# A change to a kernel

A Trainium2 kernel in raw Bass. Each change is traced through the code before it is run; then its result is given, and at the end why.

## The inputs

From the reference program:

~~~python
kernel_name = 'mk_cond_resid_d1_seqx_r2_324d77'
_drawn_inputs = setup_inputs
def setup_inputs(seed: int=0):
    np.random.seed(seed)
    _w = jnp.asarray
    def _rec_inputs():
        import jax
        import jax.numpy as jnp
        _rk = jax.random.key(seed)
        x = 7.22e-05 + 1 * jax.random.normal(jax.random.fold_in(_rk, 1), (16, 512, 1024), jnp.float32)
        _lenS = 512 - jax.random.randint(jax.random.fold_in(_rk, 7), (16,), 0, max(1, 512 // 4) + 1, jnp.int32)
        _lenS2 = 512 - jax.random.randint(jax.random.fold_in(_rk, 8), (16,), 0, max(1, 512 // 4) + 1, jnp.int32)
        cond_2048 = jax.random.bernoulli(jax.random.fold_in(_rk, 11), 0.5063, (16, 1024)).astype(jnp.float32)
        return (x, cond_2048)
    x, cond_2048 = _rec_inputs()
    def _L0_cond_setup():
        import jax, jax.numpy as jnp
        import numpy as np
        NH = 8
        NEG = -1e+30
        key = jax.random.key(seed)
        k1, k2, k3, k4 = jax.random.split(key, 4)
        B, D, T = (4, 512, 1024)
        x = jax.random.normal(k1, (B, D, T), dtype=jnp.float32)
        mask = jax.random.randint(k2, (B, T), 0, 2).astype(jnp.float32)
        lim = float(np.sqrt(6.0 / (D + D)))
        Wq = jax.random.uniform(k3, (D, D), dtype=jnp.float32, minval=-lim, maxval=lim)
        Wo = jax.random.uniform(k4, (D, D), dtype=jnp.float32, minval=-lim, maxval=lim)
        return {'x': x, 'mask': mask, 'Wq': Wq, 'Wo': Wo}
    _L0_cond_all = _L0_cond_setup()
    _L0_cond_in = {k: v for k, v in _L0_cond_all.items() if k in ('Wq', 'Wo')}
    del _L0_cond_all
    return {'x': x, 'cond_2048': cond_2048, 'L0_cond_Wq': _L0_cond_in['Wq'], 'L0_cond_Wo': _L0_cond_in['Wo']}
def setup_inputs(seed=0):
    import zlib
    import numpy as np
    out = dict(_drawn_inputs(seed))
    spreads = {}
    factors = {}
    for name, (base, spread) in spreads.items():
        noise = np.random.default_rng([zlib.crc32(name.encode()), seed]).standard_normal(out[name].shape)
        drawn = base * np.exp(spread * noise) if base else spread * noise
        out[name] = jnp.asarray(drawn.astype(out[name].dtype))
    for name, factor in factors.items():
        out[name] = (out[name] * factor).astype(out[name].dtype)
    return out
~~~

## The kernel

This version passes the check below. Parts that the changes do not touch are left out, as marked.

~~~python
from contextlib import ExitStack
import concourse.bass as bass
from concourse import mybir
P = 128
F32 = mybir.dt.float32
F32R = mybir.dt.float32r
BF16 = mybir.dt.bfloat16
F16 = mybir.dt.float16
I32 = mybir.dt.int32
ALU = mybir.AluOpType
ACT = mybir.ActivationFunctionType
AX = mybir.AxisListType
HEADS = 8
DK = 64
PAIRS = HEADS // 2
NEG = -1e30
SLOTS = 4
OPA, OPB, OPY, OPX = range(4)
class Form:
    def __init__(self, name, NT, R, T, NP, NA, NC, keeps_q):
        self.name, self.NT, self.R, self.T = name, NT, R, T
        self.C = NT * R
        self.H = self.C // 2
        self.NTALL = -(-T // R)
        self.RL = T - R * (self.NTALL - 1)
        self.NTAIL = self.NTALL - NT
        self.NP, self.NA, self.NC = NP, NA, NC
        self.keeps_q = keeps_q
    def rows(self, k):
        return self.RL if k == self.NTALL - 1 else self.R
def misc_jobs(form, has_prev, has_next):
    NT = form.NT
    table = {(h, k): [] for h in range(HEADS) for k in range(NT)}
    outs, xts = out_steps(form), \
        [(3, 4), (4, 0), (4, 0), (4, 1), (4, 1)] if NT == 5 else \
        [(3, 4), (3, 4), (3, 5), (3, 5), (3, 6), (3, 6), (3, 7), (3, 7)]
    for h in range(HEADS):
        if h < HEADS - 1 or has_next:
            table[h, 0].append(("mT", h + 1))
        if h % 2 == 1 and (h < 7 or has_next):
            table[h, 0].append(("V", ((h + 1) // 2, 0)))
            table[h, 2].append(("V", ((h + 1) // 2, 1)))
        if h < 4 or has_next:
            table[h, 3 if h == 4 else 1].append(("proj", (h // 2 + 2, h % 2)))
        if h > 0 or has_prev:
            table[h, 2].append(("L", h - 1))
    if has_prev:
        for k, at in enumerate(outs):
            table[at].append(("out", k))
    if has_next:
        for k, at in enumerate(xts):
            table[at].append(("xT", k))
        table[5, 2].append(("xbar", 0))
        table[5, 4].append(("w", 0))
    for jobs in table.values():
        assert all(name not in TWO_PARTS for name, _ in jobs[:-2])
    return table
TWO_PARTS = ("proj", "out", "w")
def out_steps(form):
    return [(1, 2), (1, 3), (1, 4), (2, 0), (2, 2)] if form.NT == 5 else \
        [(0, 5), (0, 5), (0, 6), (0, 6), (0, 7), (0, 7), (1, 1), (1, 3)]
def pool_jobs(form, has_prev, has_next):
    NT, NTAIL = form.NT, form.NTAIL
    table = {(h, k): [] for h in range(HEADS) for k in range(NT)}
    steps = list(table)
    if has_next:
        for i in range(NTAIL):
            table[0, 1 + i].append(("gather", NT + i))
            table[6, 1 + i].append(("add_w", i))
            table[7, 1 + i].append(("scatter_tail", i))
        for i in range(NT):
            table[steps[3 * NT + i // 2]].append(("gather", i))
    if has_prev:
        for i, at in enumerate(out_steps(form)):
            table[steps[steps.index(at) + 2]].append(("scatter", i))
    return table
def vector_jobs(form, has_prev, has_next):
    table = {(h, k, a): [] for h in range(HEADS) for k in range(form.NT) for a in range(2)}
    for h in range(HEADS):
        if h > 0 or has_prev:
            for quarter, at in enumerate([(2, 1), (3, 0), (3, 1), (4, 0)]):
                table[(h, *at)].append(("reciprocal", quarter))
            table[h, 4, 1].append(("scale", 0))
    if has_next:
        table[2, 4, 0].append(("masks", 0))
        table[3, 3, 1].append(("zero_masked", 0))
        steps = [at for at in table if at >= (4, 1, 0)]
        for i in range(1, form.NTALL):
            table[steps[i - 1]].append(("sum_tokens", i))
    return table
def front_jobs(form):
    return ([("xT", k, -1) for k in range(form.NT)] + [("xbar", 0, -1), ("w", 0, -1)]
            + [("proj", (g, half), 0) for g in range(2) for half in range(2)]
            + [("V", (0, 0), 0), ("V", (0, 1), 0), ("mT", 0, 0)])
def tail_jobs(form):
    return [("L", -1, 0)] + [("out", k, 0) for k in range(form.NT)]
def with_banks(form):
    def give(jobs, start, two_back):
        out = []
        for i, (name, arg, back) in enumerate(jobs):
            out.append((name, arg, (start + i) % 2, two_back[-2]))
            two_back = [two_back[-1], (name, arg, back)]
        return out, two_back
    def give_table(table, start, two_back):
        steps = list(table)
        flat, two_back = give([(*job, 0) for at in steps for job in table[at]], start, two_back)
        flat = iter(flat)
        return {at: [next(flat) for _ in table[at]] for at in steps}, two_back
    def one_later(two_back):
        return [(name, arg, back - 1) for name, arg, back in two_back]
    def count(table):
        return sum(map(len, table.values()))
# ... lines 113 to 115 left out
    at = len(front)
# ... lines 117 to 120 left out
    last, end = give_table(tables[2], at, one_later(end))
    tail, _ = give(tail_jobs(form), at + count(tables[2]), one_later(end))
    return front, first, mid, last, tail
def at_least(eng, sem, value):
    if not isinstance(value, int) or value > 0:
        eng.wait_ge(sem, value)
def wait_alone(eng, sem, value, passed):
    if not isinstance(value, int) or value > 0:
        eng.wait_ge(sem, value)
        eng.sem_inc(passed, 1)
def attention_kernel(nc, x_rows, mask_t, wq, wqT, woT, out_rows, B, T, D):
    KD = D // P
    TT = T // P
    forms = [Form("small", 5, 116, T, 4, 2, 2, True), Form("full", 8, 128, T, 2, 1, 1, False)]
    SCALE = float(DK) ** -0.5
    with ExitStack() as ctx:
        def sb(name, shape, dt, stack=ctx):
            return stack.enter_context(nc.sbuf_tensor(name, shape, dt))
        def psum(name, shape, dt):
            return ctx.enter_context(nc.psum_tensor(name, shape, dt))
        def sem(name):
            return ctx.enter_context(nc.semaphore(name))
        ST = [psum(f"scores{i}", [P, 512], F32) for i in range(3)]
        MX = [psum(f"max_scores{i}", [P, 512], F32) for i in range(2)]
        CT = psum("ctx_psum", [P, 512], F32)
        MB = [psum(f"misc{i}", [P, 512], F32) for i in range(2)]
        wqT_sb = sb("wqT_sb", [P, KD, D], F32)
        woT_sb = sb("woT_sb", [P, KD, D], F32)
        G = sb("G", [P, KD, D], F32)
# ... lines 150 to 166 left out
        l_ready, out_ready = sem("l_ready"), sem("out_ready")
        exp_done, xT_kept, hi_done, v_kept = sem("exp_done"), sem("xT_kept"), sem("hi_done"), sem("v_kept")
        xbar_kept, w_kept, ct_kept, q_kept = sem("xbar_kept"), sem("w_kept"), sem("ct_kept"), sem("q_kept")
        mx_red, mcol_done, mrow_done, lo_done = sem("mx_red"), sem("mcol_done"), sem("mrow_done"), sem("lo_done")
        ctx_done, xv_done, xsum_step, mask_step = sem("ctx_done"), sem("xv_done"), sem("xsum_step"), sem("mask_step")
        out_step, out_done, rsum_done = sem("out_step"), sem("out_done"), sem("rsum_done")
        recip_step = sem("recip_step")
        pacc_step, idx_copied, tail_added = sem("pacc_step"), sem("idx_copied"), sem("tail_added")
        sp_passed, pool_passed = sem("sp_passed"), sem("pool_passed")
        dup = [sem(f"dup{i}") for i in range(SLOTS)]
        mrow_put = [sem(f"mrow_put{i}") for i in range(2)]
        gathered, gathered_tail = sem("gathered"), sem("gathered_tail")
        scattered, scattered_tail = sem("scattered"), sem("scattered_tail")
        tensors = [{} for _ in forms]
        for f, t in zip(forms, tensors):
            def keep(name, shape, dt, stack=ctx, t=t, f=f):
                t[name] = sb(f"{f.name}_{name}", shape, dt, stack)
# ... lines 184 to 201 left out
            def keep(name, shape, dt, stack=own, t=t, f=f):
                t[name] = sb(f"{f.name}_{name}", shape, dt, stack)
# ... lines 204 to 240 left out
        def run_batches(eng, form, plan, batch, tail):
            front, first, mid, last, tail_plan = plan
            batch(0, 0, first, False, True)
            batch(1, 1, mid, True, True)
            with eng.Fori(2, B - 2, 2) as b:
                batch(b, 0, mid, True, True)
                batch(b + 1, 1, mid, True, True)
            batch(B - 2, 0, mid, True, True)
            batch(B - 1, 1, last, True, False)
            tail(tail_plan)
        def either_form(eng, body):
            eng.wait_ge(pos_done, 2)
            n = eng.value_load(n_max_i[0:1, 0:1], min_val=0, max_val=T)
            with eng.If(n <= forms[0].C):
                body(forms[0], tensors[0], plans[0])
            with eng.Else():
                body(forms[1], tensors[1], plans[1])
        @block.sync
        def _(sp):
# ... lines 260 to 262 left out
            def body(f, t, plan):
                NT, R = f.NT, f.R
                def copy_operands(s, h):
                    slot, r0, stage = h % SLOTS, DK * (h % 2), (h // 2) % 2
                    hi = t["H"][r0:r0 + DK, stage, :]
                    lo = t["L"][r0:r0 + DK, stage, :]
                    wait_alone(sp, lo_done, s - h % 2 + 2, sp_passed)
                    wait_alone(sp, s_ready, 2 * NT * (s - SLOTS + 1), sp_passed)
                    for op, half, src in ((OPA, 0, hi), (OPA, 1, lo), (OPB, 0, hi), (OPB, 1, hi), (OPY, 0, hi),
                                          (OPX, 0, lo)):
                        sp.dma_start(t["ops"][DK * half:DK * half + DK, slot, op, :].bitcast(F32),
                                     src.bitcast(F32)).then_inc(dup[slot], 16)
                def put_max_row(s, h):
                    wait_alone(sp, mrow_done, s + 1, sp_passed)
                    sp.dma_start(t["ops"][DK:DK + 1, h % SLOTS, OPX, :].bitcast(F32).rearrange("o (k r) -> o k r", r=R),
                                 t["mrow"][:, h % 2, :].bitcast(F32)).then_inc(mrow_put[h % 2], 16)
# ... lines 279 to 282 left out
                put_max_row(0, 0)
                def batch(b, par, table, has_prev, has_next):
                    for h in range(HEADS):
                        s = HEADS * b + h
                        if h < HEADS - 1 or has_next:
                            put_max_row(s + 1, h + 1)
                        if h < HEADS - 3 or has_next:
                            copy_operands(s + 3, h + 3)
# ... lines 291 to 293 left out
        def _(pool):
            nc.gpsimd.memset(ident[:], 0.0).then_inc(consts_made, 1)
            nc.gpsimd.memset(tri[:], 1.0).then_inc(consts_made, 1)
            nc.gpsimd.memset(ones_b[:], 1.0).then_inc(consts_made, 1)
            nc.gpsimd.memset(ones64[:], 1.0).then_inc(consts_made, 1)
            nc.gpsimd.memset(meanT[:], 1.0 / T).then_inc(consts_made, 1)
            pool.wait_ge(consts_made, 5)
            nc.gpsimd.affine_select(out=ident[:], in_=ident[:], compare_op=ALU.not_equal, fill=1.0, base=0,
                                    pattern=[[-1, P]], channel_multiplier=1).then_inc(consts_made, 1)
            nc.gpsimd.affine_select(out=tri[:], in_=tri[:], compare_op=ALU.is_ge, fill=0.0, base=0,
                                    pattern=[[1, P]], channel_multiplier=-1).then_inc(consts_made, 1)
            nc.gpsimd.iota(tokid_i[:], pattern=[[P, TT], [0, B]], base=0, channel_multiplier=1).then_inc(iotas_made, 1)
            def body(f, t, plan):
                NT, R, NTALL, NTAIL = f.NT, f.R, f.NTALL, f.NTAIL
                nc.gpsimd.iota(t["tileno_i"][:], pattern=[[1, NTALL]], base=0, channel_multiplier=0).then_inc(iotas_made, 1)
                nc.gpsimd.iota(t["rowno_i"][:], pattern=[[1, R]], base=0, channel_multiplier=0).then_inc(iotas_made, 1)
                nc.gpsimd.iota(t["jidx_i"][:], pattern=[[R, NTALL]], base=0, channel_multiplier=1).then_inc(iotas_made, 1)
                nc.gpsimd.iota(t["boff_i"][:], pattern=[[T, B], [0, NTALL]], base=0, channel_multiplier=0).then_inc(iotas_made, 1)
                pool.wait_ge(idx_made, 1)
                def gather(b, par, k):
                    copies = 2 if NTAIL else 1
                    if k == NT:
                        at_least(pool, scattered_tail, 16 * NTAIL * (b - 1))
                        nc.gpsimd.tensor_copy(t["idx_cur"][:R, par, NT:], t["idx"][:R, b, NT:]).then_inc(idx_copied, 1)
                        wait_alone(pool, idx_copied, copies * b + 1, pool_passed)
                    if k == 0:
                        at_least(pool, scattered, 16 * NT * (b - 1))
                        nc.gpsimd.tensor_copy(t["idx_cur"][:R, par, :NT], t["idx"][:R, b, :NT]).then_inc(idx_copied, 1)
                        wait_alone(pool, idx_copied, copies * (b + 1), pool_passed)
                    r = f.rows(k)
                    nc.gpsimd.indirect_dma_start(
                        out=t["xg"][:r, par, k, :], out_offset=None, in_=x_rows,
                        in_offset=bass.IndirectOffsetOnAxis(ap=t["idx_cur"][:r, par, k:k + 1], axis=0),
                    ).then_inc(gathered if k < NT else gathered_tail, 16)
                def scatter(par, k, done):
                    r = f.rows(k)
                    nc.gpsimd.indirect_dma_start(
                        out=out_rows, in_=t["xg"][:r, par, k, :], in_offset=None,
                        out_offset=bass.IndirectOffsetOnAxis(ap=t["idx_cur"][:r, par, k:k + 1], axis=0),
                    ).then_inc(done, 16)
                def add_w(b, par, i):
                    if i == 0:
                        at_least(pool, w_kept, b + 1)
                        at_least(pool, xsum_step, (NTALL - 1) * (b + 1))
                    r, xk = f.rows(NT + i), t["xg"][:, par, NT + i, :]
                    nc.gpsimd.tensor_tensor(xk[:r], xk[:r], t["w"][:r, par, :], ALU.add).then_inc(tail_added, 1)
                def scatter_tail(b, par, i):
                    if i == 0:
                        wait_alone(pool, tail_added, NTAIL * (b + 1), pool_passed)
                    scatter(par, NT + i, scattered_tail)
                def job(name, arg, b, par):
                    if name == "scatter":
                        wait_alone(pool, out_done, NT * (b - 1) + arg + 1, pool_passed)
                        scatter(1 - par, arg, scattered)
                    elif name == "gather":
                        gather(b + 1, 1 - par, arg)
                    elif name == "add_w":
                        add_w(b + 1, 1 - par, arg)
                    elif name == "scatter_tail":
                        scatter_tail(b + 1, 1 - par, arg)
                def add_tile(s, h, k):
                    acc, p0 = t["Pacc"][:R, h % f.NA], (NT * h + k) % f.NP
                    if k == 1:
                        at_least(pool, l_ready, s - f.NA + 1)
                        other = t["Pt"][:R, (NT * h) % f.NP]
                    else:
                        pool.wait_ge(pacc_step, (NT - 1) * s + k - 1)
                        other = acc
                    pool.wait_ge(exp_done, 2 * (NT * s + k) + 2)
                    nc.gpsimd.tensor_tensor(acc, other, t["Pt"][:R, p0], ALU.add).then_inc(pacc_step, 1)
                for k in [*range(NT, NTALL), *range(NT)]:
                    gather(0, 0, k)
                for i in range(NTAIL):
                    add_w(0, 0, i)
                for i in range(NTAIL):
                    scatter_tail(0, 0, i)
                def batch(b, par, table, has_prev, has_next):
                    jobs = pool_jobs(f, has_prev, has_next)
                    for h in range(HEADS):
                        for k in range(NT):
                            if k > 0:
                                add_tile(HEADS * b + h, h, k)
                            for name, arg in jobs[h, k]:
                                job(name, arg, b, par)
                def tail(jobs):
                    for i in range(NT):
                        pool.wait_ge(out_done, NT * (B - 1) + i + 1)
                        scatter((B - 1) % 2, i, scattered)
                    pool.wait_ge(scattered, 16 * NT * B)
                    at_least(pool, scattered_tail, 16 * NTAIL * B)
                run_batches(pool, f, plan, batch, tail)
            either_form(pool, body)
        @block.scalar
        def _(act):
# ... lines 388 to 390 left out
            def body(f, t, plan):
                NT, R, C, H = f.NT, f.R, f.C, f.H
                def job(name, arg, bank, b, par):
                    if name == "xT":
                        act.wait_ge(xT_ready, NT * (b + 1) + arg + 1)
                        at_least(act, proj_ready, 2 * PAIRS * (b + 1))
                        nc.scalar.copy(t["xcT"][:, :, R * arg:R * arg + R],
                                       MB[bank][:, 0:KD * R].rearrange("p (c r) -> p c r", c=KD)).then_inc(xT_kept, 1)
                    elif name == "xbar":
                        act.wait_ge(xbar_ready, b + 2)
                        at_least(act, w_ready, b + 1)
                        nc.scalar.copy(t["xbarT"][:].rearrange("p k n -> p (k n)"), MB[bank][:, 0:KD * P]).then_inc(xbar_kept, 1)
                    elif name == "w":
                        act.wait_ge(w_ready, b + 2)
                        at_least(act, out_done, NT * b)
                        at_least(act, tail_added, f.NTAIL * b)
                        nc.scalar.copy(t["w"][:, 1 - par, :], MB[bank][:, 0:D]).then_inc(w_kept, 1)
                    elif name == "proj":
                        g, half = arg
                        p = PAIRS * b + g
                        act.wait_ge(proj_ready, 2 * p + half + 1)
                        at_least(act, lo_done, 2 * p - 2)
                        at_least(act, dup[(2 * g) % SLOTS], 96 * (2 * b + g // 2))
                        at_least(act, dup[(2 * g + 1) % SLOTS], 96 * (2 * b + g // 2))
                        at_least(act, v_ready, 2 * p - 2)
                        cols = slice(half * H, half * H + H)
                        q = MB[bank][:, 0:H]
                        if f.keeps_q:
                            nc.scalar.copy(t["Q"][:, g % 2, cols], q).then_inc(q_kept, 1)
                            act.wait_ge(q_kept, 2 * p + half + 1)
                            q = t["Q"][:, g % 2, cols]
                        nc.scalar.copy(t["H"][:, g % 2, cols], q).then_inc(hi_done, 1)
                    elif name == "V":
                        g, part = arg
                        p = PAIRS * b + g
                        n = min(4, NT - 4 * part)
                        act.wait_ge(v_ready, 2 * p + part + 1)
                        at_least(act, pv_done, NT * (2 * p - 2))
                        nc.scalar.copy(t["V"][:R, g % 2, 4 * part:4 * part + n, :],
                                       MB[bank][:R, 0:n * P].rearrange("r (k c) -> r k c", k=n)).then_inc(v_kept, 1)
                def keep_ctx(s, h):
                    act.wait_ge(pv_done, NT * (s + 1))
                    at_least(act, ctx_done, s)
                    nc.scalar.copy(t["ctxraw"][:], CT[:, 0:H]).then_inc(ct_kept, 1)
                for name, arg, bank, before in plan[0]:
                    job(name, arg, bank, 0 if name in ("proj", "V") else -1, 1)
                def batch(b, par, table, has_prev, has_next):
                    for h in range(HEADS):
                        s = HEADS * b + h
                        for k in range(NT):
                            if k == 1 and (h > 0 or has_prev):
                                keep_ctx(s - 1, h - 1)
                            n = NT * s + k
                            if h == 0 and k == 0:
                                act.wait_ge(mask_step, 3 * (b + 1))
                            at_least(act, pv_done, n - f.NP + 1)
                            ko, so = k - f.NP, s
                            while ko < 0:
                                ko, so = ko + NT, so - 1
                            at_least(act, pacc_step, (NT - 1) * so + max(ko, 1))
                            for half in range(2):
                                act.wait_ge(s_ready, 2 * n + half + 1)
                                nc.scalar.activation(t["Pt"][:R, (NT * h + k) % f.NP, half, :],
                                                     ST[(2 * (NT * h + k) + half) % 3][:R, 0:H], ACT.Exp,
                                                     bias=t["kbias"][:R, par, k:k + 1],
                                                     scale=SCALE).then_inc(exp_done, 1)
                            for name, arg, bank, before in table[h, k]:
                                job(name, arg, bank, b, par)
                def tail(jobs):
                    keep_ctx(HEADS * B - 1, HEADS - 1)
# ... lines 461 to 463 left out
        def _(dve):
# ... lines 465 to 487 left out
            def body(f, t, plan):
                NT, R, C, H, NTALL = f.NT, f.R, f.C, f.H, f.NTALL
# ... lines 490 to 503 left out
                nc.vector.scalar_tensor_tensor(out=t["jl"][:], in0=t["jh"][:], scalar=-float(R), in1=pos[:],
                                               op0=ALU.mult, op1=ALU.add).then_inc(place_step, 1)
                hot_shape = [P, TT * B, NTALL]
                flat = lambda a: a[:].rearrange("p t b -> p (t b)").unsqueeze(2).to_broadcast(hot_shape)
# ... lines 508 to 512 left out
                nc.vector.tensor_tensor(t["hot_tile"][:].rearrange("p t b i -> p (t b) i"), hot_f, flat(tokid),
                                        ALU.mult).then_inc(onehots_made, 1)
                for tt in range(TT):
                    nc.vector.tensor_tensor(t["hot_row"][:, tt], t["rowno"][:].unsqueeze(1).to_broadcast([P, B, R]),
# ... lines 517 to 519 left out
                nc.vector.tensor_tensor(t["idx"][:R], ST[2][:R, 0:B * NTALL].rearrange("p (b i) -> p b i", b=B),
                                        t["boff"][:R], ALU.add).then_inc(idx_made, 1)
                nc.vector.memset(t["ops"][DK:P, :, OPX, :].bitcast(F32), 0.0)
                nc.vector.memset(t["ops"][DK:P, :, OPY, :].bitcast(F32), 0.0).then_inc(place_step, 1)
                chain += 1
                dve.wait_ge(place_step, chain)
                nc.vector.memset(t["ops"][DK:DK + 1, :, OPY, :].bitcast(F32), 1.0).then_inc(ops_cleared, 1)
                def masks(b, par):
                    n = n_all[:, bass.ds(b, 1)]
                    j = t["jidx"][:, 0:NT]
                    at_least(dve, exp_done, 2 * NT * HEADS * (b - 1))
                    at_least(dve, out_done, NT * (b - 1))
                    nc.vector.tensor_scalar(t["valid"][:, par, :], j, n, None, ALU.is_lt).then_inc(mask_step, 1)
                    nc.vector.tensor_scalar(t["inv"][:, par, :], j, n, None, ALU.is_ge).then_inc(mask_step, 1)
                    nc.vector.tensor_scalar(t["kbias"][:, par, :], j, n, NEG, ALU.is_ge, ALU.mult).then_inc(mask_step, 1)
                    dve.wait_ge(mask_step, 3 * (b + 1))
                def zero_masked(b, par, k):
                    at_least(dve, gathered, 16 * NT * (b + 1))
                    at_least(dve, xT_ready, NT * b + k + 1 - f.NA)
                    nc.vector.tensor_scalar(t["xv"][:R, k % f.NA, :], t["xg"][:R, par, k, :], t["valid"][:R, par, k:k + 1],
                                            None, ALU.mult).then_inc(xv_done, 1)
                def sum_tokens(b, par, k):
                    acc, r = t["xsum"], f.rows(k)
                    if k == 1:
                        at_least(dve, gathered, 16 * NT * (b + 1))
                        at_least(dve, gathered_tail, 16 * f.NTAIL * (b + 1))
                        at_least(dve, xbar_ready, b)
                        other = t["xg"][:R, par, 0, :]
                    else:
                        dve.wait_ge(xsum_step, (NTALL - 1) * b + k - 1)
                        other = acc[:r]
                    nc.vector.tensor_tensor(acc[:r], other, t["xg"][:r, par, k, :], ALU.add).then_inc(xsum_step, 1)
                def reduce_max(s, h, m):
                    dve.wait_ge(mx_ready, 2 * NT * s + m + 1)
                    nc.vector.tensor_reduce(t["mxp"][:R, h % 2, m // 2, m % 2:m % 2 + 1], MX[m % 2][:R, 0:H], AX.X,
                                            ALU.max).then_inc(mx_red, 1)
                    if m == 2 * NT - 1:
                        dve.wait_ge(mx_red, 2 * NT * (s + 1))
                        at_least(dve, mT_ready, s - 1)
                        nc.vector.tensor_reduce(t["mcol"][:R, h % 2, :], t["mxp"][:R, h % 2], AX.X, ALU.max,
                                                negate=True).then_inc(mcol_done, 1)
                def job(name, arg, bank, b, par, s):
                    if name == "mT":
                        h = arg
                        dve.wait_ge(mT_ready, s + 1)
                        at_least(dve, mrow_put[h % 2], 16 * ((HEADS // 2) * b + h // 2))
                        nc.vector.tensor_copy(t["mrow"][:, h % 2, :], MB[bank][:NT, 0:R]).then_inc(mrow_done, 1)
                    elif name == "proj":
                        g, half = arg
                        p = PAIRS * b + g
                        dve.wait_ge(hi_done, 2 * p + half + 1)
                        cols = slice(half * H, half * H + H)
                        q = t["Q"][:, g % 2, cols] if f.keeps_q else MB[bank][:, 0:H]
                        nc.vector.tensor_tensor(t["L"][:, g % 2, cols], q,
                                                t["H"][:, g % 2, cols].bitcast(F32), ALU.subtract).then_inc(lo_done, 1)
                    elif name == "L":
                        dve.wait_ge(l_ready, s + 1)
                        at_least(dve, ctx_done, s)
                        nc.vector.tensor_scalar(t["rsum"][:], MB[bank][:, 0:H], 1e-30, None,
                                                ALU.max).then_inc(rsum_done, 1)
                    elif name == "out":
                        finish_tile(b - 1, 1 - par, arg, bank)
                    elif name == "xT":
                        if arg + 1 < NT:
                            zero_masked(b + 1, 1 - par, arg + 1)
                def reciprocal(s, quarter):
                    dve.wait_ge(rsum_done, s + 1)
                    cols = slice(H * quarter // 4, H * (quarter + 1) // 4)
                    nc.vector.reciprocal(t["rsum"][:, cols], t["rsum"][:, cols]).then_inc(recip_step, 1)
                def scale(s, h, b, par):
                    dve.wait_ge(recip_step, 4 * (s + 1))
                    dve.wait_ge(ct_kept, s + 1)
                    if h == 0:
                        at_least(dve, out_ready, NT * (b - f.NC + 1))
                    for half in range(2):
                        r0, pr = DK * half, DK * (h % 2)
                        last = nc.vector.tensor_tensor(
                            t["ctxT"][pr:pr + DK, par % f.NC, h // 2, half * H:half * H + H],
                            t["rsum"][r0:r0 + DK, :], t["ctxraw"][r0:r0 + DK, :], ALU.mult)
                    last.then_inc(ctx_done, 1)
                def alone(name, arg, b, par, h):
                    if name == "reciprocal":
                        reciprocal(HEADS * b + h, arg)
                    elif name == "scale":
                        if h < 0:
                            scale(HEADS * b + h, HEADS + h, b - 1, 1 - par)
                        else:
                            scale(HEADS * b + h, h, b, par)
                    elif name == "masks":
                        masks(b + 1, 1 - par)
                    elif name == "zero_masked":
                        zero_masked(b + 1, 1 - par, arg)
                    elif name == "sum_tokens":
                        sum_tokens(b + 1, 1 - par, arg)
                def finish_tile(b, par, k, bank):
                    xk = t["xg"][:R, par, k, :]
                    dve.wait_ge(out_ready, NT * b + k + 1)
                    dve.wait_ge(w_kept, b + 1)
                    at_least(dve, out_done, NT * b + k)
                    nc.vector.scalar_tensor_tensor(out=t["xsum"][:R], in0=MB[bank][:R, 0:D],
                                                   scalar=t["valid"][:R, par, k:k + 1], in1=xk, op0=ALU.mult,
                                                   op1=ALU.add).then_inc(out_step, 1)
                    dve.wait_ge(out_step, NT * b + k + 1)
                    nc.vector.scalar_tensor_tensor(out=xk, in0=t["w"][:R, par, :], scalar=t["inv"][:R, par, k:k + 1],
                                                   in1=t["xsum"][:R], op0=ALU.mult, op1=ALU.add).then_inc(out_done, 1)
                masks(0, 0)
                zero_masked(0, 0, 0)
# ... lines 627 to 640 left out
                def batch(b, par, table, has_prev, has_next):
                    extras = vector_jobs(f, has_prev, has_next)
                    late = []
                    for h in range(HEADS):
                        s = HEADS * b + h
                        for k in range(NT):
                            for a in range(2):
                                if h < HEADS - 2 or has_next:
                                    reduce_max(s + 2, h + 2, 2 * k + a)
                                due = [j for j in table[h, k] if j[0] not in TWO_PARTS] if a == 1 else late
                                for name, arg, bank, before in due:
                                    job(name, arg, bank, b, par, s + 1 if name == "mT" else s - 1)
                                if a == 1:
                                    late = [j for j in table[h, k] if j[0] in TWO_PARTS]
                                for name, arg in extras[h, k, a]:
                                    alone(name, arg, b, par, h - 1)
                    assert not late
                def tail(jobs):
                    for name, arg, bank, before in jobs:
                        job(name, arg, bank, B, B % 2, HEADS * B - 1)
                        if name == "L":
                            for quarter in range(4):
                                alone("reciprocal", quarter, B, B % 2, -1)
                            alone("scale", 0, B, B % 2, -1)
                run_batches(dve, f, plan, batch, tail)
            either_form(dve, body)
        @block.tensor
        def _(pe):
# ... lines 669 to 674 left out
            for u in range(TT):
                last = nc.tensor.matmul(ST[1][:, 0:B], ones_b[:], mask_b[:, u, :], start=(u == 0), stop=(u == TT - 1))
            last.then_inc(counted, 1)
            pe.wait_ge(loaded, 48)
            for k in range(KD):
                at_least(pe, g_kept, k - 1)
                for m in range(KD):
                    last = nc.tensor.matmul(MB[k % 2][:, 0:D], wq_sb[:, m, P * k:P * k + P], woT_sb[:, m, :],
                                            start=(m == 0), stop=(m == KD - 1))
                last.then_inc(g_made, 1)
            def body(f, t, plan):
                NT, R, C, H, NTALL = f.NT, f.R, f.C, f.H, f.NTALL
                pe.wait_ge(onehots_made, TT + 1)
                with pe.Fori(0, B) as b:
                    for tt in range(TT):
                        last = nc.tensor.matmul(ST[2][:R, bass.ds(b * NTALL, NTALL)], t["hot_row"][:, tt, b, :],
                                                t["hot_tile"][:, tt, b, :], start=(tt == 0), stop=(tt == TT - 1))
                    last.then_inc(perm_made, 1)
                pe.wait_ge(g_kept, KD)
                def tile_cols(i):
                    return slice(R * i, R * i + R)
                def half_cols(i):
                    return slice(H * i, H * i + H)
                def max_scores(s, s4, h, m):
                    ops = t["ops"][:, h % SLOTS]
                    if m == 0:
                        pe.wait_ge(dup[h % SLOTS], 96 * (s4 + 1))
                    at_least(pe, mx_red, 2 * NT * s + m - 1)
                    nc.tensor.matmul(MX[m % 2][:R, 0:H], ops[:, OPA, tile_cols(m // 2)], ops[:, OPB, half_cols(m % 2)],
                                     start=True, stop=True).then_inc(mx_ready, 1)
# ... lines 705 to 719 left out
                def times_values(s, p, h, k):
                    if k == 0:
                        at_least(pe, ct_kept, s)
                        at_least(pe, v_kept, 2 * p + 2)
                    for half in range(2):
                        pe.wait_ge(exp_done, 2 * (NT * s + k) + half + 1)
                        last = nc.tensor.matmul(CT[DK * half:DK * half + DK, 0:H],
                                                t["V"][:R, (h // 2) % 2, k, DK * (h % 2):DK * (h % 2) + DK],
                                                t["Pt"][:R, (NT * h + k) % f.NP, half, :],
                                                start=(k == 0), stop=(k == NT - 1))
                    last.then_inc(pv_done, 1)
# ... lines 731 to 747 left out
                def job(name, arg, bank, before, b, par, s, chunks=range(KD)):
# ... lines 749 to 780 left out
                    elif name == "V":
                        g, part = arg
                        pe.wait_ge(q_kept if f.keeps_q else lo_done, 2 * (PAIRS * b + g) + 2)
                        for i in range(min(4, NT - 4 * part)):
                            cols = tile_cols(4 * part + i)
# ... lines 786 to 788 left out
                            nc.tensor.matmul(mb[:R, P * i:P * i + P], t["H"][:, g % 2, cols], identR[:],
                                             start=True, stop=False)
                            last = nc.tensor.matmul(mb[:R, P * i:P * i + P], t["L"][:, g % 2, cols], identR[:],
                                                    start=False, stop=True)
                        last.then_inc(v_ready, 1)
                    elif name == "mT":
                        pe.wait_ge(mcol_done, s + 1)
                        nc.tensor.transpose(mb[:NT, 0:R], t["mcol"][:R, arg % 2, :], ident[:R, :R]).then_inc(mT_ready, 1)
                    elif name == "L":
                        pe.wait_ge(pacc_step, (NT - 1) * (s + 1))
                        for half in range(2):
                            last = nc.tensor.matmul(mb[DK * half:DK * half + DK, 0:H], ones64[:R, :],
                                                    t["Pacc"][:R, arg % HEADS % f.NA, half, :], start=True, stop=True)
                        last.then_inc(l_ready, 1)
                    elif name == "out":
                        if chunks[0] == 0:
                            pe.wait_ge(ctx_done, HEADS * b)
                        for c in chunks:
                            last = nc.tensor.matmul(mb[:R, 0:D], t["ctxT"][:, (1 - par) % f.NC, c, tile_cols(arg)],
                                                    woT_sb[:, c, :], start=(c == 0), stop=(c == KD - 1))
                        if c == KD - 1:
                            last.then_inc(out_ready, 1)
                for (name, arg, bank, before), (_, _, b) in zip(plan[0], front_jobs(f)):
                    if before:
# ... lines 813 to 819 left out
                def misc(jobs, b, par, s, part):
                    for name, arg, bank, before in jobs:
                        sj = s + 1 if name == "mT" else s - 1
                        if name in TWO_PARTS:
                            job(name, arg, bank, before, b, par, sj, range(KD // 2 * part, KD // 2 * (part + 1)))
                        elif part == (name == "xT"):
                            job(name, arg, bank, before, b, par, sj)
                def batch(b, par, table, has_prev, has_next):
                    for h in range(HEADS):
                        s = HEADS * b + h
                        for k in range(NT):
                            ahead = h < HEADS - 2 or has_next
                            if ahead:
                                max_scores(s + 2, 2 * b + (h + 2) // SLOTS, h + 2, 2 * k)
                            scores(s, (HEADS // 2) * b + h // 2, h, k)
                            misc(table[h, k], b, par, s, 0)
                            if ahead:
                                max_scores(s + 2, 2 * b + (h + 2) // SLOTS, h + 2, 2 * k + 1)
                            if k > 0:
                                times_values(s, PAIRS * b + h // 2, h, k - 1)
                            elif h > 0:
                                times_values(s - 1, PAIRS * b + (h - 1) // 2, h - 1, NT - 1)
                            elif has_prev:
                                times_values(s - 1, PAIRS * b - 1, HEADS - 1, NT - 1)
                            misc(table[h, k], b, par, s, 1)
                def tail(jobs):
                    times_values(HEADS * B - 1, PAIRS * B - 1, HEADS - 1, NT - 1)
                    for name, arg, bank, before in jobs:
                        job(name, arg, bank, before, B, B % 2, HEADS * B - 1)
                run_batches(pe, f, plan, batch, tail)
            either_form(pe, body)
def kernel(x, cond_2048, L0_cond_Wq, L0_cond_Wo):
# ... lines 852 to 855 left out
    B, D, T = x.shape
# ... lines 857 to 866 left out
    ins = [nc.dram_tensor(n, a.shape, F32, kind="ExternalInput").ap() for n, a in arrays.items()]
    out = nc.dram_tensor("out_rows", (B * T, D), F32, kind="ExternalOutput").ap()
# ... lines 869 to 872 left out
~~~

## The check

Each version is built for the chip and then run in the instruction-level simulator with its race detector on. The run must end, and the outputs must be finite and agree with the reference within bounds. A version can fail by a data race, a semaphore race, a deadlock, NaN or inf, wrong values, a read of memory that it has not written, or a refusal by the build. The simulator fills memory that was never written with NaN and refuses most reads of bytes that still belong to an earlier tile. The race detector takes semaphore waits and drains, with what follows from them, as order. Queue order serves between TensorE's matmuls and transposes, except in the row-tile case below; on another engine it does not order a compute instruction's write after an earlier compute instruction's read, whatever the distance. It also counts as data races, when nothing orders them, two engines on one PSUM bank and 32-partition quadrant, reads included; two matmuls from different row tiles of one tiling mode into one bank and quadrant; and two Pool instructions in which different Q7 cores both read or both write the same 16 partitions, the cores being counted from each operand's start partition. A wait on an engine's compute instruction covers its earlier compute instructions. Most reads of SBUF or PSUM bytes last written under another tensor's name are refused, padding included.

## Change 1, to the kernel above

~~~diff
--- before.py
+++ after.py
@@ -32,7 +32,7 @@
     NT = form.NT
     table = {(h, k): [] for h in range(HEADS) for k in range(NT)}
     outs, xts = out_steps(form), \
-        [(3, 4), (4, 0), (4, 0), (4, 1), (4, 1)] if NT == 5 else \
+        [(3, 2), (3, 3), (3, 4), (4, 0), (4, 0)] if NT == 5 else \
         [(3, 4), (3, 4), (3, 5), (3, 5), (3, 6), (3, 6), (3, 7), (3, 7)]
     for h in range(HEADS):
         if h < HEADS - 1 or has_next:
@@ -41,7 +41,7 @@
             table[h, 0].append(("V", ((h + 1) // 2, 0)))
             table[h, 2].append(("V", ((h + 1) // 2, 1)))
         if h < 4 or has_next:
-            table[h, 3 if h == 4 else 1].append(("proj", (h // 2 + 2, h % 2)))
+            table[h, 1 if h % 2 else 3].append(("proj", (h // 2 + 2, h % 2)))
         if h > 0 or has_prev:
             table[h, 2].append(("L", h - 1))
     if has_prev:
@@ -50,29 +50,32 @@
     if has_next:
         for k, at in enumerate(xts):
             table[at].append(("xT", k))
-        table[5, 2].append(("xbar", 0))
+        table[5, 0].append(("xbar", 0))
         table[5, 4].append(("w", 0))
     for jobs in table.values():
         assert all(name not in TWO_PARTS for name, _ in jobs[:-2])
     return table
 TWO_PARTS = ("proj", "out", "w")
+LATE = ("proj", "out", "w", "mT")
 def out_steps(form):
-    return [(1, 2), (1, 3), (1, 4), (2, 0), (2, 2)] if form.NT == 5 else \
+    return [(1, 0), (1, 3), (1, 4), (2, 0), (2, 1)] if form.NT == 5 else \
         [(0, 5), (0, 5), (0, 6), (0, 6), (0, 7), (0, 7), (1, 1), (1, 3)]
 def pool_jobs(form, has_prev, has_next):
     NT, NTAIL = form.NT, form.NTAIL
     table = {(h, k): [] for h in range(HEADS) for k in range(NT)}
     steps = list(table)
+    scatters = [steps[steps.index(at) + 2] for at in out_steps(form)]
+    gathers = [max(steps[steps.index(at) + 2], (1, 4)) for at in scatters]
+    if has_prev:
+        for i, at in enumerate(scatters):
+            table[at].append(("scatter", i))
     if has_next:
         for i in range(NTAIL):
             table[0, 1 + i].append(("gather", NT + i))
             table[6, 1 + i].append(("add_w", i))
             table[7, 1 + i].append(("scatter_tail", i))
         for i in range(NT):
-            table[steps[3 * NT + i // 2]].append(("gather", i))
-    if has_prev:
-        for i, at in enumerate(out_steps(form)):
-            table[steps[steps.index(at) + 2]].append(("scatter", i))
+            table[gathers[i]].append(("gather", i))
     return table
 def vector_jobs(form, has_prev, has_next):
     table = {(h, k, a): [] for h in range(HEADS) for k in range(form.NT) for a in range(2)}
@@ -81,10 +84,12 @@
             for quarter, at in enumerate([(2, 1), (3, 0), (3, 1), (4, 0)]):
                 table[(h, *at)].append(("reciprocal", quarter))
             table[h, 4, 1].append(("scale", 0))
+        if h > 1 or has_prev:
+            table[h, 0, 0].append(("scale", 1))
     if has_next:
         table[2, 4, 0].append(("masks", 0))
-        table[3, 3, 1].append(("zero_masked", 0))
-        steps = [at for at in table if at >= (4, 1, 0)]
+        table[3, 1, 1].append(("zero_masked", 0))
+        steps = [at for at in table if at >= (3, 4, 0)]
         for i in range(1, form.NTALL):
             table[steps[i - 1]].append(("sum_tokens", i))
     return table
@@ -175,8 +180,9 @@
         sp_passed, pool_passed = sem("sp_passed"), sem("pool_passed")
         dup = [sem(f"dup{i}") for i in range(SLOTS)]
         mrow_put = [sem(f"mrow_put{i}") for i in range(2)]
-        gathered, gathered_tail = sem("gathered"), sem("gathered_tail")
-        scattered, scattered_tail = sem("scattered"), sem("scattered_tail")
+        gathered = [sem(f"gathered{i}") for i in range(TT)]
+        scattered = [sem(f"scattered{i}") for i in range(TT)]
+        gathered_tail, scattered_tail = sem("gathered_tail"), sem("scattered_tail")
         tensors = [{} for _ in forms]
         for f, t in zip(forms, tensors):
             def keep(name, shape, dt, stack=ctx, t=t, f=f):
@@ -311,20 +317,21 @@
                 nc.gpsimd.iota(t["boff_i"][:], pattern=[[T, B], [0, NTALL]], base=0, channel_multiplier=0).then_inc(iotas_made, 1)
                 pool.wait_ge(idx_made, 1)
                 def gather(b, par, k):
-                    copies = 2 if NTAIL else 1
+                    copies = NT + (1 if NTAIL else 0)
                     if k == NT:
                         at_least(pool, scattered_tail, 16 * NTAIL * (b - 1))
                         nc.gpsimd.tensor_copy(t["idx_cur"][:R, par, NT:], t["idx"][:R, b, NT:]).then_inc(idx_copied, 1)
                         wait_alone(pool, idx_copied, copies * b + 1, pool_passed)
-                    if k == 0:
-                        at_least(pool, scattered, 16 * NT * (b - 1))
-                        nc.gpsimd.tensor_copy(t["idx_cur"][:R, par, :NT], t["idx"][:R, b, :NT]).then_inc(idx_copied, 1)
-                        wait_alone(pool, idx_copied, copies * (b + 1), pool_passed)
+                    if k < NT:
+                        at_least(pool, scattered[k], 16 * (b - 1))
+                        nc.gpsimd.tensor_copy(t["idx_cur"][:R, par, k:k + 1],
+                                              t["idx"][:R, b, k:k + 1]).then_inc(idx_copied, 1)
+                        wait_alone(pool, idx_copied, copies * b + copies - NT + k + 1, pool_passed)
                     r = f.rows(k)
                     nc.gpsimd.indirect_dma_start(
                         out=t["xg"][:r, par, k, :], out_offset=None, in_=x_rows,
                         in_offset=bass.IndirectOffsetOnAxis(ap=t["idx_cur"][:r, par, k:k + 1], axis=0),
-                    ).then_inc(gathered if k < NT else gathered_tail, 16)
+                    ).then_inc(gathered[k] if k < NT else gathered_tail, 16)
                 def scatter(par, k, done):
                     r = f.rows(k)
                     nc.gpsimd.indirect_dma_start(
@@ -344,7 +351,7 @@
                 def job(name, arg, b, par):
                     if name == "scatter":
                         wait_alone(pool, out_done, NT * (b - 1) + arg + 1, pool_passed)
-                        scatter(1 - par, arg, scattered)
+                        scatter(1 - par, arg, scattered[arg])
                     elif name == "gather":
                         gather(b + 1, 1 - par, arg)
                     elif name == "add_w":
@@ -378,8 +385,9 @@
                 def tail(jobs):
                     for i in range(NT):
                         pool.wait_ge(out_done, NT * (B - 1) + i + 1)
-                        scatter((B - 1) % 2, i, scattered)
-                    pool.wait_ge(scattered, 16 * NT * B)
+                        scatter((B - 1) % 2, i, scattered[i])
+                    for i in range(NT):
+                        pool.wait_ge(scattered[i], 16 * B)
                     at_least(pool, scattered_tail, 16 * NTAIL * B)
                 run_batches(pool, f, plan, batch, tail)
             either_form(pool, body)
@@ -534,14 +542,15 @@
                     nc.vector.tensor_scalar(t["kbias"][:, par, :], j, n, NEG, ALU.is_ge, ALU.mult).then_inc(mask_step, 1)
                     dve.wait_ge(mask_step, 3 * (b + 1))
                 def zero_masked(b, par, k):
-                    at_least(dve, gathered, 16 * NT * (b + 1))
+                    dve.wait_ge(gathered[k], 16 * (b + 1))
                     at_least(dve, xT_ready, NT * b + k + 1 - f.NA)
                     nc.vector.tensor_scalar(t["xv"][:R, k % f.NA, :], t["xg"][:R, par, k, :], t["valid"][:R, par, k:k + 1],
                                             None, ALU.mult).then_inc(xv_done, 1)
                 def sum_tokens(b, par, k):
                     acc, r = t["xsum"], f.rows(k)
                     if k == 1:
-                        at_least(dve, gathered, 16 * NT * (b + 1))
+                        for i in range(NT):
+                            dve.wait_ge(gathered[i], 16 * (b + 1))
                         at_least(dve, gathered_tail, 16 * f.NTAIL * (b + 1))
                         at_least(dve, xbar_ready, b)
                         other = t["xg"][:R, par, 0, :]
@@ -586,25 +595,26 @@
                     dve.wait_ge(rsum_done, s + 1)
                     cols = slice(H * quarter // 4, H * (quarter + 1) // 4)
                     nc.vector.reciprocal(t["rsum"][:, cols], t["rsum"][:, cols]).then_inc(recip_step, 1)
-                def scale(s, h, b, par):
-                    dve.wait_ge(recip_step, 4 * (s + 1))
-                    dve.wait_ge(ct_kept, s + 1)
-                    if h == 0:
-                        at_least(dve, out_ready, NT * (b - f.NC + 1))
-                    for half in range(2):
-                        r0, pr = DK * half, DK * (h % 2)
-                        last = nc.vector.tensor_tensor(
-                            t["ctxT"][pr:pr + DK, par % f.NC, h // 2, half * H:half * H + H],
-                            t["rsum"][r0:r0 + DK, :], t["ctxraw"][r0:r0 + DK, :], ALU.mult)
-                    last.then_inc(ctx_done, 1)
+                def scale(s, h, b, par, half):
+                    if half == 0:
+                        dve.wait_ge(recip_step, 4 * (s + 1))
+                        dve.wait_ge(ct_kept, s + 1)
+                        if h == 0:
+                            at_least(dve, out_ready, NT * (b - f.NC + 1))
+                    r0, pr = DK * half, DK * (h % 2)
+                    last = nc.vector.tensor_tensor(
+                        t["ctxT"][pr:pr + DK, par % f.NC, h // 2, half * H:half * H + H],
+                        t["rsum"][r0:r0 + DK, :], t["ctxraw"][r0:r0 + DK, :], ALU.mult)
+                    if half == 1:
+                        last.then_inc(ctx_done, 1)
                 def alone(name, arg, b, par, h):
                     if name == "reciprocal":
                         reciprocal(HEADS * b + h, arg)
                     elif name == "scale":
                         if h < 0:
-                            scale(HEADS * b + h, HEADS + h, b - 1, 1 - par)
+                            scale(HEADS * b + h, HEADS + h, b - 1, 1 - par, arg)
                         else:
-                            scale(HEADS * b + h, h, b, par)
+                            scale(HEADS * b + h, h, b, par, arg)
                     elif name == "masks":
                         masks(b + 1, 1 - par)
                     elif name == "zero_masked":
@@ -647,21 +657,23 @@
                             for a in range(2):
                                 if h < HEADS - 2 or has_next:
                                     reduce_max(s + 2, h + 2, 2 * k + a)
-                                due = [j for j in table[h, k] if j[0] not in TWO_PARTS] if a == 1 else late
+                                due = [j for j in table[h, k] if j[0] not in LATE] if a == 1 else late
                                 for name, arg, bank, before in due:
                                     job(name, arg, bank, b, par, s + 1 if name == "mT" else s - 1)
                                 if a == 1:
-                                    late = [j for j in table[h, k] if j[0] in TWO_PARTS]
+                                    late = [j for j in table[h, k] if j[0] in LATE]
                                 for name, arg in extras[h, k, a]:
-                                    alone(name, arg, b, par, h - 1)
+                                    alone(name, arg, b, par, h - 1 if k > 0 else h - 2)
                     assert not late
                 def tail(jobs):
+                    alone("scale", 1, B, B % 2, -2)
                     for name, arg, bank, before in jobs:
                         job(name, arg, bank, B, B % 2, HEADS * B - 1)
                         if name == "L":
                             for quarter in range(4):
                                 alone("reciprocal", quarter, B, B % 2, -1)
-                            alone("scale", 0, B, B % 2, -1)
+                            for half in range(2):
+                                alone("scale", half, B, B % 2, -1)
                 run_batches(dve, f, plan, batch, tail)
             either_form(dve, body)
         @block.tensor
@@ -822,7 +834,7 @@
                         sj = s + 1 if name == "mT" else s - 1
                         if name in TWO_PARTS:
                             job(name, arg, bank, before, b, par, sj, range(KD // 2 * part, KD // 2 * (part + 1)))
-                        elif part == (name == "xT"):
+                        elif part == (name in ("xT", "mT")):
                             job(name, arg, bank, before, b, par, sj)
                 def batch(b, par, table, has_prev, has_next):
                     for h in range(HEADS):
~~~

### Trace

1. The diff, hunk by hunk.
 - `misc_jobs`: the NT=5 `xts` become (3,2),(3,3),(3,4),(4,0),(4,0). `proj` goes to k=3 for even h and k=1 for odd h. `xbar` goes to (5,0). These are MB bank users.
 - `LATE` is new and adds "mT". The small `out_steps` become (1,0),(1,3),(1,4),(2,0),(2,1).
 - `pool_jobs`: gathers sit two steps after the scatter of the same tile, at (1,4) or later.
 - `vector_jobs`: `scale` is split into halves 0 and 1; `zero_masked` and `sum_tokens` move earlier.
 - Semaphores: `gathered` and `scattered` become lists of TT.
 - `gather`: a one-column `idx_cur` copy per tile, with new `idx_copied` counts.
 - `scatter`, pool tail, `zero_masked`, `sum_tokens`: waits per tile.
 - `scale`/`alone`: a `half` argument, and h-2 at k=0.
 - DVE batch: mT is handled with the late jobs, one half-step on; the tail gains scale halves.
 - PE `misc`: mT is issued in part 1 instead of part 0.

2. Which form runs? The mask is Bernoulli 0.5063 over 1024 tokens, with mean 518 and deviation 16. The largest of 16 counts is near 550, below C = 5*116 = 580. So `n <= forms[0].C` holds and the NT=5 form is the one executed.

3. `proj` placement. Pair g=2 is at (0,3) and (1,1), g=3 at (2,3) and (3,1), and the next batch's g=0 at (4,3) and (5,1). SP copies head 4 at its iteration h=1 after `lo_done >= s - h%2 + 2` = 8b+6, which is both halves of pair 4b+2. `max_scores` for head 4 starts at (2,0), after (1,1). ACT's `at_least(act, v_ready, 2*p - 2)` asks for V of pair p-2, issued at (2(g-2)-1, 0 and 2), which is earlier. The order is consistent.

4. `idx_copied` counts with NT=5 and a tail: copies = 6. In the front, k=NT waits 6*0+1 = 1, and k=0..4 wait 0+6-5+k+1 = 2..6. For b=1 the tail wants 7, then 8..12. The increments occur in that order, tail at (0,1) and tiles from (1,4). The counts agree.

5. Gather against scatter. Scatter steps are (1,2),(2,0),(2,1),(2,2),(2,3); gathers are (1,4),(2,2),(2,3),(2,4),(3,0). Scatter of tile k for b-1 comes before gather of tile k for b+1, and that gather waits `scattered[k] >= 16*(b)` through argument b+1. This covers every scatter of tiles in batches 0..b-1, so the xg slot is free.

6. `scale` halves. Half 1 for head h-2 runs at (h,0,0), with s = 8b+h-2. At h=0 with has_prev this is head 6 of the previous batch, and at h=1 it is head 7: `h < 0` gives HEADS+h = 6 or 7 with b-1. `ctx_done` rises in half 1, so `out` at (1,0), wanting `ctx_done >= HEADS*b`, needs scale half 1 at (1,0,0). In that half-step DVE first runs `reduce_max(s+2, h+2, 0)`, which needs only the max_scores that PE issued at the start of (1,0). No cycle arises here. `rsum` and `ctxraw` are overwritten at L, step (h,2), after `ctx_done`, which also closes.

7. Now the mT move, with the banks. `give` assigns `(start + i) % 2` in list order and sets `before` to the job two back in that order, `two_back[-2]`. List order at a step follows the appends: mT first, then V, then `out`, `xT`, `xbar`. PE `misc` no longer issues in list order, since `elif part == (name in ("xT", "mT"))` delays mT to part 1 while V, `xbar` and the first chunks of `out` run in part 0. Can a job's `before` be an mT not yet issued, or not yet able to be copied out?

8. Batch 0 (has_prev False, has_next True). At (0,0) the list is mT alone; at (1,0) it is mT, V; at (2,0) mT; at (3,0) mT, V. The next user of the mT bank at odd h is `proj` at (h,1), issued after `max_scores(..., 2)` of that step, so DVE's `reduce_max` m=2 can pass and DVE can then copy mT at (h,1,0). This is safe through h=3.

9. At (4,0) the list is mT(5), xT 3, xT 4. The banks are a, 1-a, a, so xT 4 reuses mT's bank and its `before` is mT(5). All three are issued in part 1 of (4,0), in that order. The bank wait for xT 4 must be for mT's copy, whose increment is `nc.vector.tensor_copy(t["mrow"]...).then_inc(mrow_done, 1)`. The text of `bank_left` and where `job` calls it are left out; `before` is passed to `job` for this purpose.

10. Where does DVE copy mT(5)? mT is in `LATE`, so at (4,0,1) it goes into `late`, and it is run at (4,1,0). That half-step begins with `reduce_max(s + 2, h + 2, 2 * k + a)`, here m=2, with `dve.wait_ge(mx_ready, 2 * NT * s + m + 1)`. That is the third max_scores matmul of head 6. PE has issued m=0 and m=1 in step (4,0); m=2 is the first instruction of step (4,1), behind `misc(..., 1)` of (4,0). So PE stands at xT 4 for `mrow_done`, DVE stands for `mx_ready`, and the increment each wants lies behind the other's wait. In the earlier code mT was copied in `due` at a=1 of its own step, after `reduce_max` m=1, which PE had issued before part 1; that release is gone.

11. Does another party break the cycle? `mx_ready` is incremented only by PE's `max_scores`, and `mrow_done` only by the mT job on DVE. ACT handles only the xT copies and SP only consumes `mrow_done`. Nothing else releases either wait.

12. More of the same. At (5,0) the list is mT(6), V, xbar: `xbar` has mT's bank and is issued in part 0, while mT is issued in part 1, so PE would wait on a copy of a transpose it has not issued. In batch 1 at (1,0), mT, V, out gives `out` the same order fault. Were the bank wait absent, the mT transpose would write inside the open `out` accumulation, so that reading does not rescue the change. V before mT inside (1,0) and (3,0) uses different banks and closes.

13. Remaining places. `sum_tokens` from (3,4,0) waits all `gathered[i]`, issued by (3,0). `zero_masked` at (3,1,1) waits `gathered[0]`, issued at (1,4). Its bytes in `xg` come from that gather. The semaphore lists add 14 semaphores, a small growth against the 256 on the core, of which some are reserved; the present total cannot be formed.

14. Weighing. The index counts, per-tile semaphores and scale halves hold. The cycle at (4,0) of batch 0 comes first and is independent of timing, given that the hidden bank wait guards MB reuse. The forecast is a deadlock between PE and DVE.

Verdict before the run: it deadlocks (chance of passing: 4 in 100).

### Result

The version deadlocked.

~~~text
DeadlockException: Deadlock detected!
simulate(): machine quiescent with 7 timeline(s) still parked — deadlock:
  Core 0: PE waits for DVE, DVE waits for PE.
  The program has branches, so an instruction said to be still to come may never run.
  Core 0: PE is stuck at I-21949 (EventSemaphore, just before kernel.py:767): mrow_done (Sem138) is 5 and must be >= 6. DVE I-14322 (TensorCopy, kernel.py:575) would add 1, but comes 2 instructions after I-14319, where DVE is stuck; 90 more instructions would add to it.
  Core 0: DVE is stuck at I-14319 (TensorReduce, kernel.py:563): mx_ready (Sem118) is 62 and must be >= 63. PE I-21955 (Matmult, kernel.py:715) would add 1, but comes 5 instructions after I-21949, where PE is stuck; 1185 more instructions would add to it.
  Core 0: ACT is stuck at I-6279 (EventSemaphore, just before kernel.py:405): xT_ready (Sem120) is 9 and must be >= 10. PE I-21953 (Matmult, kernel.py:767) would add 1, but comes 4 instructions after I-21949, where PE is stuck; 68 more instructions would add to it.
  Core 0: PL is stuck at I-1670 (TensorTensor, kernel.py:370): exp_done (Sem128) is 42 and must be >= 44. ACT I-6287 (Activation, kernel.py:461) would add 1, but comes 5 instructions after I-6279, where ACT is stuck; 1205 more instructions would add to it.
  Core 0: SP is stuck at I-147 (EventSemaphore, just before kernel.py:283): mrow_done (Sem138) is 5 and must be >= 6. DVE I-14322 (TensorCopy, kernel.py:575) would add 1, but comes 2 instructions after I-14319, where DVE is stuck; 90 more instructions would add to it.
~~~

## Trying a fix

Step 10 found this cycle: PE lacks `mrow_done` 6, DVE lacks `mx_ready` 63. The repair tried here keeps the late mT and makes list order, hence banks and `before`, match issue order: mT last. It also cures step 12's `xbar` and `out` faults. The NT=8 `scale` needs an earlier half 1.

~~~diff
--- before.py
+++ after.py
@@ -36,6 +36,4 @@
         [(3, 4), (3, 4), (3, 5), (3, 5), (3, 6), (3, 6), (3, 7), (3, 7)]
     for h in range(HEADS):
-        if h < HEADS - 1 or has_next:
-            table[h, 0].append(("mT", h + 1))
         if h % 2 == 1 and (h < 7 or has_next):
             table[h, 0].append(("V", ((h + 1) // 2, 0)))
@@ -53,4 +51,7 @@
         table[5, 0].append(("xbar", 0))
         table[5, 4].append(("w", 0))
+    for h in range(HEADS):
+        if h < HEADS - 1 or has_next:
+            table[h, 0].append(("mT", h + 1))
     for jobs in table.values():
         assert all(name not in TWO_PARTS for name, _ in jobs[:-2])
@@ -85,5 +86,7 @@
                 table[(h, *at)].append(("reciprocal", quarter))
             table[h, 4, 1].append(("scale", 0))
-        if h > 1 or has_prev:
+            if form.NT > 5:
+                table[h, 4, 1].append(("scale", 1))
+        if form.NT == 5 and (h > 1 or has_prev):
             table[h, 0, 0].append(("scale", 1))
     if has_next:
@@ -667,5 +670,6 @@
                     assert not late
                 def tail(jobs):
-                    alone("scale", 1, B, B % 2, -2)
+                    if NT == 5:
+                        alone("scale", 1, B, B % 2, -2)
                     for name, arg, bank, before in jobs:
                         job(name, arg, bank, B, B % 2, HEADS * B - 1)
~~~

At (4,0) mT(5) now follows xT 4 and waits for xT 3's copy; its bank is next wanted at (4,3). Everywhere the second job after an mT comes at (h,1) or later, behind max_scores m=2 where that is issued. In the unrun NT=8 form, `out` at (0,5) no longer awaits a `ctx_done` from (1,0,0). Job counts and batch ends stay. The hidden bank arithmetic and a race masked by the deadlock remain the risks. Chance of passing: 82 in 100.

The patched version passed the check.

The run confirms that this cycle is gone and the executed NT=5 form passes; the version was not run on a chip. Putting mT last cures the fault and keeps the late copy, adding no waits. The hunks were not tested separately, and the NT=8 hunks never executed. They put both `scale` halves back at (h,4,1), giving up the spread in that form. That mT(5) waits for xT 3's copy rests on the left-out `bank_left`.

## Why change 1 failed

`with_banks` alternates the MB banks in list order, so PE has to issue the jobs that share a bank in that order, and on PE the wait of a bank's next user has to come after the matmul that the copy-out stands behind. Both are rules of the code's own waits. Before the change DVE copied mT at a=1 of its own step, behind only m=1. A chip would likely hang too: the Trainium skill on hangs names unsatisfiable semaphore waits as a cause.

The trace in hindsight. Steps 9 and 10 decided it.

Step 6 is false in "`rsum` and `ctxraw` are overwritten at L, step (h,2)": `ctxraw` is written by ACT's `keep_ctx`, called at k == 1, which waits on `ctx_done` itself; the conclusion stands for NT=5. Step 14's "scale halves hold" is false for NT=8: there PE's `out` at (0,5) wants `ctx_done` at 8b, whose last increment the change put at DVE's (1,0,0), behind max_scores that PE issues after that `out`.

Step 11's "ACT handles only the xT copies" is false: ACT also copies xbar, w, proj and V and runs the exponentials; none of these increments either semaphore.

Steps 7 to 9 rested on the left-out `bank_left`; the `mrow_done` wait just before the xT matmul settles that for xT 4. Step 12's faults at (5,0) and batch 1's (1,0) were not reached; the patched version puts mT last, has neither, and passed.

To carry over. When a job's copy-out is moved one half-step later on one engine, list who reuses its bank under the rotation, and check that no reuse wait on the issuing engine precedes the instruction that the delayed copy stands behind. When issue order is changed as well, check that the jobs sharing a bank are still issued in the order of the list that assigns the banks; as far as the banks go, neighbours in different banks may change places. Check each form of the kernel, the one that the inputs do not select included.
